# A change to a kernel

A Trainium2 kernel in raw Bass. Each change is traced through the code before it is run; then its result is given, and at the end why.

## The inputs

The reference program's inputs, by name, type and shape:

~~~text
x: float32 [16, 512, 256]
adj: float32 [16, 512, 512]
L0_gnn_W: float32 [256, 256]
L0_gnn_b: float32 [256]
L1_gnn_W1: float32 [256, 256]
L1_gnn_b1: float32 [256]
L1_gnn_W2: float32 [256, 256]
L1_gnn_b2: float32 [256]
L1_gnn_W3: float32 [256, 256]
L1_gnn_b3: float32 [256]
~~~

## The kernel

This version passes the check below.

~~~python
from contextlib import ExitStack
import concourse.bass as bass
from concourse import mybir
ALU = mybir.AluOpType
ACT = mybir.ActivationFunctionType
F32 = mybir.dt.float32
F32R = mybir.dt.float32r
P = 128
RING = 3
DMA = 16
EPS = 1e-5
ONES = 2
H_ROW = 320
WARM = 18
def build(nc, xT, x, adjT, adj, w0, w123, b03, b12, out):
    NB = x.shape[0]
    T = x.shape[2]
    F = x.shape[3]
    KF = F // P
    N = T * P
    TURNS = (NB - 1) // RING
    assert NB == TURNS * RING + 1
    with ExitStack() as ctx:
        def sb(name, shape, dt):
            return ctx.enter_context(nc.sbuf_tensor(name, shape, dt))
        def sem(name):
            return ctx.enter_context(nc.semaphore(name))
        xT_raw = sb("xT_raw", [P, T, F], F32)
        x_raw = sb("x_raw", [P, T, F], F32)
        adj_raw = sb("adj_raw", [P, T, N], F32)
        adj_rows = sb("adj_rows", [P, T, N], F32)
        w_raw = sb("w_raw", [P, 4, KF, F], F32)
        b03_all = sb("b03_all", [P, 2 * F], F32)
        b0_all, b3_all = b03_all[:, 0:F], b03_all[:, F:2 * F]
        b12_col = sb("b12_col", [P, 16], F32)
        b1_col, b2_col = b12_col[:, 0:KF], b12_col[:, KF:2 * KF]
        zeros = sb("zeros", [P, F], F32R)
        eps_col = sb("eps_col", [P, 1], F32)
        sqrt_eps = sb("sqrt_eps", [P, 1], F32)
        def pair(name, shape):
            return sb(name + "_hi", shape, F32R), sb(name + "_lo", shape, F32R)
        w_both = sb("w_both", [P, 4, KF, 2, F], F32R)
        w_hi, w_lo = w_both[:, :, :, 0, :], w_both[:, :, :, 1, :]
        adj_hi, adj_lo = pair("adj", [P, RING, T, N])
        x1_hi, x1_lo = pair("x1", [P, T, F])
        s2_hi, s2_lo = pair("s2", [P, T, F])
        inv_rows = sb("inv_rows", [P, T], F32)
        std1 = sb("std1", [P, T], F32)
        xT_hi, xT_lo = pair("xT", [P, T, F])
        g_hi, g_lo = pair("g", [P, KF, N])
        x2_hi, x2_lo = pair("x2", [P, KF, N])
        x3_hi, x3_lo = pair("x3", [P, KF, N])
        s3_hi, s3_lo = pair("s3", [P, T, F])
        h_hi, h_lo = pair("h", [P, T, H_ROW])
        h_half = sb("h_half", [P, F], F32)
        s3_half = sb("s3_half", [P, F], F32)
        xb = sb("xb", [P, T, F], F32)
        v1 = sb("v1", [P, T, F], F32)
        x1 = sb("x1", [P, T, F], F32)
        x1b = sb("x1b", [P, RING, T, F], F32)
        v2 = sb("v2", [P, T, F], F32)
        y = sb("y", [P, T, F], F32)
        rows = sb("rows", [P, T], F32)
        stats1 = sb("stats1", [P, T, 6], F32)
        stats2 = sb("stats2", [P, T, 6], F32)
        moments1 = sb("moments1", [P, T, 2], F32)
        moments2 = sb("moments2", [P, T, 2], F32)
        std2 = sb("std2", [P, T], F32)
        rstd1 = sb("rstd1", [P, T], F32)
        rstd2 = sb("rstd2", [P, T], F32)
        bank_b = [ctx.enter_context(nc.psum_tensor(f"bank_b{j}", [P, 512], F32)) for j in range(T)]
        bank_a = [ctx.enter_context(nc.psum_tensor(f"bank_a{j}", [P, 512], F32)) for j in range(T)]
        w0_loaded = sem("w0_loaded")
        w123_loaded = sem("w123_loaded")
        b03_loaded = sem("b03_loaded")
        b12_loaded = sem("b12_loaded")
        xT1_loaded = sem("xT1_loaded")
        xT_loaded = sem("xT_loaded")
        x_loaded = sem("x_loaded")
        adj_loaded = [sem(f"adj_half{n}_loaded") for n in range(2)]
        adj1_loaded = [sem(f"adj1_half{n}_loaded") for n in range(2)]
        adj0_second_split = sem("adj0_second_split")
        x1_first_split = sem("x1_first_split")
        x1_loaded = sem("x1_loaded")
        rows_loaded = sem("rows_loaded")
        rows_ready = sem("rows_ready")
        inv_rows_ready = sem("inv_rows_ready")
        stored = sem("stored")
        eps_set = sem("eps_set")
        zeros_set = sem("zeros_set")
        ones_set = sem("ones_set")
        w_hi_ready = sem("w_hi_ready")
        w1_split = sem("w1_split")
        w_split = sem("w_split")
        w0_hi_ready = sem("w0_hi_ready")
        w0_split = sem("w0_split")
        xT_hi_ready = sem("xT_hi_ready")
        xT_split = sem("xT_split")
        adj_hi_ready = sem("adj_hi_ready")
        adj_split = sem("adj_split")
        xb_ready = sem("xb_ready")
        p0_done = sem("p0_done")
        p1_done = sem("p1_done")
        p2_done = sem("p2_done")
        p3_done = sem("p3_done")
        p4_done = sem("p4_done")
        p5_done = sem("p5_done")
        p6_done = sem("p6_done")
        p7_done = sem("p7_done")
        h_joined = sem("h_joined")
        s3_joined = sem("s3_joined")
        h_second_half = sem("h_second_half")
        s3_second_half = sem("s3_second_half")
        h_hi_ready = sem("h_hi_ready")
        h_split = sem("h_split")
        inv_ready = sem("inv_ready")
        v1_ready = sem("v1_ready")
        stats1_ready = sem("stats1_ready")
        moments1_ready = sem("moments1_ready")
        std1_ready = sem("std1_ready")
        rstd1_ready = sem("rstd1_ready")
        x1_ready = sem("x1_ready")
        x1b_ready = sem("x1b_ready")
        x1_hi_ready = sem("x1_hi_ready")
        x1_split = sem("x1_split")
        g_hi_ready = sem("g_hi_ready")
        g_split = sem("g_split")
        x2_hi_ready = sem("x2_hi_ready")
        x2_split = sem("x2_split")
        s2_hi_ready = sem("s2_hi_ready")
        s2_split = sem("s2_split")
        x3_hi_ready = sem("x3_hi_ready")
        x3_split = sem("x3_split")
        s3_hi_ready = sem("s3_hi_ready")
        s3_split = sem("s3_split")
        v2_ready = sem("v2_ready")
        stats2_ready = sem("stats2_ready")
        moments2_ready = sem("moments2_ready")
        std2_ready = sem("std2_ready")
        rstd2_ready = sem("rstd2_ready")
        y_ready = sem("y_ready")
        def at(batch, per, n):
            turn, r = batch
            return turn * (RING * per) + (r * per + n)
        def out_of(batch):
            return v1 if batch is LAST else y
        def before(batch, n=1):
            return batch[0], batch[1] - n
        def slot(batch):
            return batch[1] % RING
        FIRST, LAST = (0, 0), (TURNS - 1, RING)
        second = before(FIRST, -1)
        def three_passes(pe, acc, st, mv, start, stop):
            pe.matmul(acc, st[0], mv[0], start=start, stop=False)
            pe.matmul(acc, st[0], mv[1], start=False, stop=False)
            return pe.matmul(acc, st[1], mv[0], start=False, stop=stop)
        adj1_raw = adj_rows
        xT1_raw, x1_raw = y, v2
        def bank_g(batch):
            return bank_b[0:2] if batch is FIRST else bank_a[2:4]
        def bank_x2(batch):
            return bank_b[2:4] if batch is FIRST else bank_a[0:2]
        def bank_s2(batch):
            return bank_b if batch is FIRST else bank_a
        def bank_v1(batch):
            return bank_a if batch is second else bank_b
        s3_last_hi, s3_last_lo = h_hi[:, :, 0:F], h_lo[:, :, 0:F]
        block = ctx.enter_context(nc.Block())
        @block.sync
        def _(sp):
            sp.sem_inc(stored, DMA)
            def half_of(half, n):
                return slice(half * n // 2, (half + 1) * n // 2)
            sp.sem_inc(rows_ready, 2 * T)
            sp.dma_start(xT_raw[:, :, :], xT[0]).then_inc(xT_loaded, DMA)
            high = half_of(1, T)
            sp.dma_start(adj_raw[:, high, :], adjT[0, :, high, :]).then_inc(adj_loaded[1], DMA)
            sp.dma_start(b03_all[:, :], b03.partition_broadcast(P)).then_inc(b03_loaded, DMA)
            sp.dma_start(xT1_raw[:, :, :], xT[1]).then_inc(xT1_loaded, DMA)
            sp.dma_start(adj1_raw[:, high, :], adjT[1, :, high, :]).then_inc(adj1_loaded[1], DMA)
            sp.dma_start(w_raw[:, 1:4, :, :], w123).then_inc(w123_loaded, DMA)
            sp.dma_start(b12_col[:, 0:2 * KF], b12).then_inc(b12_loaded, DMA)
            def load(i):
                for half in range(2):
                    tiles = half_of(half, T)
                    sp.wait_ge(adj_split, i * T + ((half + 1) * T // 2 - T))
                    sp.dma_start(adj_raw[:, tiles, :], adjT[i, :, tiles, :]).then_inc(adj_loaded[half], DMA)
                sp.wait_ge(xT_split, i * 2)
                sp.dma_start(xT_raw[:, :, :], xT[i]).then_inc(xT_loaded, DMA)
                sp.wait_ge(xb_ready, i * T)
                sp.dma_start(x_raw[:, :, :], x[i]).then_inc(x_loaded, DMA)
                sp.wait_ge(rows_ready, i * T)
                sp.dma_start(adj_rows[:, :, :], adj[i]).then_inc(rows_loaded, DMA)
            with sp.Fori(2, NB) as i:
                load(i)
                sp.wait_ge(y_ready, (i - 1) * T)
                sp.dma_start(out[i - 2], y[:, :, :]).then_inc(stored, DMA)
            sp.wait_ge(y_ready, (NB - 1) * T)
            sp.dma_start(out[NB - 2], y[:, :, :]).then_inc(stored, DMA)
            for j in range(T):
                sp.wait_ge(y_ready, (NB - 1) * T + j + 1)
                sp.dma_start(out[NB - 1, :, j, :], out_of(LAST)[:, j, :]).then_inc(stored, DMA)
            sp.wait_ge(stored, (1 + NB - 1 + T) * DMA)
        @block.tensor
        def _(pe):
            def xw_product(done, bank, st, n, ready, side_by_side=False):
                for j in range(T):
                    ready(j)
                    for k in range(KF):
                        hi, lo = st[0](k, j), st[1](k, j)
                        mv = w_hi[:, n, k, :], w_lo[:, n, k, :]
                        if side_by_side and j == 0 and k == 0:
                            pe.matmul(bank[j][:, 0:2 * F], hi, w_both[:, n, k, :, :], start=True, stop=False)
                            mm = pe.matmul(bank[j][:, 0:F], lo, mv[0], start=False, stop=False)
                        else:
                            mm = three_passes(pe, bank[j][:, 0:F], (hi, lo), mv, k == 0, k == KF - 1)
                    mm.then_inc(done, 1)
            def columns(t):
                return lambda k, j: t[:, k, j * P:(j + 1) * P]
            def features(t):
                return lambda k, j: t[:, j, k * P:(k + 1) * P]
            def p0(nxt, reader, read, banks=bank_b):
                def ready(j):
                    if j % (T // 2) == 0:
                        pe.wait_ge(xT_split, at(nxt, 2, j // (T // 2) + 1))
                    if reader is not None:
                        pe.wait_ge(reader, at(read, T, j + 1))
                xw_product(p0_done, banks, (features(xT_hi), features(xT_lo)), 0, ready,
                           side_by_side=reader is not None)
            def warm_up():
                pe.wait_ge(zeros_set, 1)
                for _ in range(WARM):
                    pe.matmul(bank_a[T - 1][:, 0:F], zeros[:, 0:P], zeros[:, :], start=True, stop=True)
            def p0_first():
                for j in range(T):
                    half = j // (T // 2)
                    pe.wait_ge(xT_hi_ready, half + 1)
                    for k in range(KF):
                        pe.matmul(bank_b[j][:, 0:F], features(xT_hi)(k, j), w_hi[:, 0, k, :], start=k == 0, stop=False)
                    pe.wait_ge(w0_split, 1)
                    for k in range(KF):
                        pe.matmul(bank_b[j][:, 0:F], features(xT_hi)(k, j), w_lo[:, 0, k, :], start=False, stop=False)
                    pe.wait_ge(xT_split, half + 1)
                    for k in range(KF):
                        mm = pe.matmul(bank_b[j][:, 0:F], features(xT_lo)(k, j), w_hi[:, 0, k, :],
                                       start=False, stop=k == KF - 1)
                    mm.then_inc(p0_done, 1)
            def p1_first(tiles):
                for k in range(T):
                    pe.wait_ge(h_split, max(k + 1, len(tiles)))
                    if k == 1:
                        pe.wait_ge(adj0_second_split, 1)
                    else:
                        pe.wait_ge(adj_split, k + 1)
                    for j in tiles:
                        cols = slice(j * P, (j + 1) * P)
                        mm = three_passes(pe, bank_b[j][:, 0:F + ONES],
                                          (adj_hi[:, 0, k, cols], adj_lo[:, 0, k, cols]),
                                          (h_hi[:, k, 0:F + ONES], h_lo[:, k, 0:F + ONES]), k == 0, k == T - 1)
                        if k == T - 1:
                            mm.then_inc(p1_done, 1)
            def p2_first(tiles):
                for k in tiles:
                    if k < T - 1:
                        pe.wait_ge(x1_first_split, k + 1)
                    else:
                        pe.wait_ge(x1_split, T)
                    for f in range(KF):
                        cols = slice(f * P, (f + 1) * P)
                        mm = three_passes(pe, bank_g(FIRST)[f][:, :], (x1_hi[:, k, cols], x1_lo[:, k, cols]),
                                          (adj_hi[:, 0, k, :], adj_lo[:, 0, k, :]), k == 0, k == T - 1)
                        if k == T - 1:
                            mm.then_inc(p2_done, 1)
            def p1(new, tiles=range(T)):
                if new is not second:
                    pe.wait_ge(h_split, at(new, T, T))
                    pe.wait_ge(adj_split, at(new, T, T))
                s = slot(new)
                width = F + ONES if new is second else F
                for j in tiles:
                    cols = slice(j * P, (j + 1) * P)
                    for k in range(T):
                        if new is second and j == 0:
                            pe.wait_ge(h_split, at(new, T, k + 1))
                            pe.wait_ge(adj_split, at(new, T, k + 1))
                        mm = three_passes(pe, bank_v1(new)[j][:, 0:width],
                                          (adj_hi[:, s, k, cols], adj_lo[:, s, k, cols]),
                                          (h_hi[:, k, 0:width], h_lo[:, k, 0:width]), k == 0, k == T - 1)
                    mm.then_inc(p1_done, 1)
            def adj_product_T(batch, done, banks, st, split):
                s = slot(batch)
                for f in range(KF):
                    cols = slice(f * P, (f + 1) * P)
                    for k in range(T):
                        if f == 0:
                            pe.wait_ge(split, at(batch, T, k + 1))
                        mm = three_passes(pe, banks[f][:, :], (st[0][:, k, cols], st[1][:, k, cols]),
                                          (adj_hi[:, s, k, :], adj_lo[:, s, k, :]), k == 0, k == T - 1)
                    mm.then_inc(done, 1)
            def p2(new):
                adj_product_T(new, p2_done, bank_a[2:4], (x1_hi, x1_lo), x1_split)
            def p3(new):
                pe.wait_ge(g_split, at(new, KF, KF))
                for f in range(KF):
                    cols = slice(f * P, (f + 1) * P)
                    for k in range(KF):
                        mm = three_passes(pe, bank_x2(new)[f][:, :], (w_hi[:, 1, k, cols], w_lo[:, 1, k, cols]),
                                          (g_hi[:, k, :], g_lo[:, k, :]), k == 0, k == KF - 1)
                    mm.then_inc(p3_done, 1)
            def p4(old):
                pe.wait_ge(x2_split, at(old, KF, KF))
                xw_product(p4_done, bank_s2(old), (columns(x2_hi), columns(x2_lo)), 2, lambda j: None)
            def p5(old):
                adj_product_T(old, p5_done, bank_a[0:2], (s2_hi, s2_lo), s2_split)
            def p6(old, reader, read):
                def ready(j):
                    pe.wait_ge(reader, at(read, T, j + 1))
                pe.wait_ge(x3_split, at(old, KF, KF))
                xw_product(p6_done, bank_b, (columns(x3_hi), columns(x3_lo)), 3, ready, side_by_side=True)
            def p6_last(old):
                for k in range(KF):
                    pe.wait_ge(x3_split, at(LAST, KF, k + 1))
                    for j in range(T):
                        cols = slice(j * P, (j + 1) * P)
                        if k == 0 and j < T // 2:
                            pe.wait_ge(v2_ready, at(old, T, j + 1))
                        mm = three_passes(pe, bank_b[j][:, 0:F], (x3_hi[:, k, cols], x3_lo[:, k, cols]),
                                          (w_hi[:, 3, k, :], w_lo[:, 3, k, :]), k == 0, k == KF - 1)
                        if k == KF - 1:
                            mm.then_inc(p6_done, 1)
            def p7(old, tiles=range(T), banks=bank_b):
                pe.wait_ge(s3_split, at(old, T, T))
                hi, lo = (s3_last_hi, s3_last_lo) if old is LAST else (s3_hi, s3_lo)
                s = slot(old)
                for j in tiles:
                    cols = slice(j * P, (j + 1) * P)
                    for k in range(T):
                        mm = three_passes(pe, banks[j][:, 0:F],
                                          (adj_hi[:, s, k, cols], adj_lo[:, s, k, cols]),
                                          (hi[:, k, :], lo[:, k, :]), k == 0, k == T - 1)
                    mm.then_inc(p7_done, 1)
            def step(new):
                old, nxt = before(new), before(new, -1)
                p5(old)
                p2(new)
                p6(old, v1_ready, new)
                p3(new)
                p7(old)
                p0(nxt, v2_ready, old)
                p4(new)
                p1(nxt)
            warm_up()
            pe.wait_ge(w0_hi_ready, 1)
            p0_first()
            pe.wait_ge(ones_set, 2 * T)
            p1_first(range(0, T // 2))
            for j in range(T // 2, T):
                p1_first(range(j, j + 1))
            p2_first(range(0, 1))
            p0(second, None, None, bank_a)
            p2_first(range(1, T))
            p1(second, range(0, 1))
            pe.wait_ge(w1_split, 1)
            p3(FIRST)
            p1(second, range(1, 3))
            pe.wait_ge(w_split, 2)
            p4(FIRST)
            p1(second, range(3, T))
            with pe.Fori(0, TURNS - 1) as turn:
                for r in range(1, RING + 1):
                    step((turn, r))
            for r in range(1, RING):
                step((TURNS - 1, r))
            old = before(LAST)
            p5(old)
            p2(LAST)
            p6(old, v1_ready, LAST)
            p3(LAST)
            p7(old, range(0, 2))
            p4(LAST)
            p5(LAST)
            p7(old, range(2, 3), bank_a)
            p6_last(old)
            p7(old, range(3, T), bank_a)
            p7(LAST)
        @block.scalar
        def _(act):
            def copy_hi(dst, src):
                return act.activation(dst, src, ACT.Copy)
            def split_w(n):
                act.wait_ge(w123_loaded, DMA)
                copy_hi(w_hi[:, n, :, :], w_raw[:, n, :, :]).then_inc(w_hi_ready, 1)
            def split_xT(nxt, half):
                tiles = slice(half * T // 2, (half + 1) * T // 2)
                if nxt is second:
                    act.wait_ge(xT1_loaded, DMA)
                elif nxt is FIRST:
                    act.wait_ge(xT_loaded, DMA)
                else:
                    act.wait_ge(xT_loaded, at(nxt, DMA, 0))
                if nxt is not FIRST:
                    act.wait_ge(p0_done, at(nxt, T, 0))
                raw = xT1_raw if nxt is second else xT_raw
                copy_hi(xT_hi[:, tiles, :], raw[:, tiles, :]).then_inc(xT_hi_ready, 1)
            def split_adj(nxt, k):
                if k % (T // 2) == 0:
                    if nxt is FIRST:
                        act.wait_ge(adj_loaded[k // (T // 2)], DMA)
                    elif nxt is second:
                        act.wait_ge(adj1_loaded[k // (T // 2)], DMA)
                    else:
                        act.wait_ge(adj_loaded[k // (T // 2)], at(nxt, DMA, 0))
                raw = adj1_raw if nxt is second else adj_raw
                copy_hi(adj_hi[:, slot(nxt), k, :], raw[:, k, :]).then_inc(adj_hi_ready, 1)
            def row_sum(nxt, j):
                if j == 0:
                    act.wait_ge(rows_loaded, at(nxt, DMA, -DMA))
                act.activation(adj_rows[:, j, :], adj_rows[:, j, :], ACT.Copy,
                               accum_out=rows[:, j:j + 1]).then_inc(rows_ready, 1)
            def h(new, banks=bank_b, tiles=range(T)):
                for j in tiles:
                    if j == 0 and new is not FIRST and new is not second:
                        act.wait_ge(p0_done, at(new, T, 1))
                        act.activation(h_half[:, :], banks[0][:, F:2 * F], ACT.Copy).then_inc(h_second_half, 1)
                        act.wait_ge(h_joined, at(new, 1, -1))
                    else:
                        act.wait_ge(p0_done, at(new, T, j + 1))
                    copy_hi(h_hi[:, j, 0:F], banks[j][:, 0:F]).then_inc(h_hi_ready, 1)
            def s2(old):
                for j in range(T):
                    act.wait_ge(p4_done, at(old, T, j + 1))
                    copy_hi(s2_hi[:, j, :], bank_s2(old)[j][:, 0:F]).then_inc(s2_hi_ready, 1)
            def s3(old):
                hi = s3_last_hi if old is LAST else s3_hi
                for j in range(T):
                    if j == 0 and old is not LAST:
                        act.wait_ge(p6_done, at(old, T, 1))
                        act.activation(s3_half[:, :], bank_b[0][:, F:2 * F], ACT.Copy).then_inc(s3_second_half, 1)
                        act.wait_ge(s3_joined, at(old, 1, 1))
                    else:
                        act.wait_ge(p6_done, at(old, T, j + 1))
                    copy_hi(hi[:, j, :], bank_b[j][:, 0:F]).then_inc(s3_hi_ready, 1)
            def std_1(new, j):
                act.wait_ge(moments1_ready, at(new, T, j + 1))
                act.activation(std1[:, j:j + 1], moments1[:, j, 1:2], ACT.Sqrt,
                               bias=eps_col[:, :]).then_inc(std1_ready, 1)
            def x1_split_hi(new, j):
                act.wait_ge(x1_ready, at(new, T, j + 1))
                copy_hi(x1_hi[:, j, :], x1[:, j, :]).then_inc(x1_hi_ready, 1)
            def norm1(new, ahead, turns=range(T + 1)):
                for j in turns:
                    if j < T:
                        std_1(new, j)
                    if j >= 1:
                        x1_split_hi(new, j - 1)
                        if ahead is not None:
                            split_adj(ahead, j - 1)
            def g(new, f):
                act.wait_ge(p2_done, at(new, KF, f + 1))
                copy_hi(g_hi[:, f, :], bank_g(new)[f][:, :]).then_inc(g_hi_ready, 1)
            def relu_split(done, batch, f, bank, bias, hi, ready):
                act.wait_ge(done, at(batch, KF, f + 1))
                act.activation(hi[:, f, :], bank[:, :], ACT.Relu, bias=bias[:, f:f + 1])
                act.activation(bank[:, :], bank[:, :], ACT.Relu,
                               bias=bias[:, f:f + 1]).then_inc(ready, 1)
            def x2(new, f):
                if f == 0 and new is not FIRST:
                    act.wait_ge(x3_split, at(before(new), KF, KF))
                relu_split(p3_done, new, f, bank_x2(new)[f], b1_col, x2_hi, x2_hi_ready)
            def x3(old, f):
                if f == 0:
                    act.wait_ge(x2_split, at(old, KF, KF))
                relu_split(p5_done, old, f, bank_a[f], b2_col, x3_hi, x3_hi_ready)
            def norm2(old, tiles=range(T), nxt=None):
                for j in tiles:
                    act.wait_ge(moments2_ready, at(old, T, j + 1))
                    act.activation(std2[:, j:j + 1], moments2[:, j, 1:2], ACT.Sqrt,
                                   bias=eps_col[:, :]).then_inc(std2_ready, 1)
                    if nxt is not None:
                        row_sum(nxt, j)
            def step(new, last=False, ahead=True):
                old, nxt = before(new), before(new, -1)
                x3(old, 0)
                x3(old, 1)
                g(new, 0)
                if not last:
                    split_xT(nxt, 0)
                    split_xT(nxt, 1)
                g(new, 1)
                s3(old)
                x2(new, 0)
                x2(new, 1)
                if not last:
                    norm2(old, nxt=nxt)
                    h(nxt)
                    s2(new)
                    norm1(nxt, before(new, -2) if ahead else None)
            low = slice(0, T // 2)
            act.dma_start(w_raw[:, 0, :, :], w0).then_inc(w0_loaded, DMA)
            act.dma_start(adj_raw[:, low, :], adjT[0, :, low, :]).then_inc(adj_loaded[0], DMA)
            act.wait_ge(eps_set, 1)
            act.activation(sqrt_eps[:, :], eps_col[:, :], ACT.Sqrt)
            act.dma_start(x_raw[:, :, :], x[0]).then_inc(x_loaded, DMA)
            act.dma_start(adj1_raw[:, low, :], adjT[1, :, low, :]).then_inc(adj1_loaded[0], DMA)
            act.dma_start(x1_raw[:, :, :], x[1]).then_inc(x1_loaded, DMA)
            split_xT(FIRST, 0)
            split_xT(FIRST, 1)
            h(FIRST, tiles=range(0, 1))
            split_adj(FIRST, 0)
            h(FIRST, tiles=range(1, 2))
            split_adj(FIRST, 1)
            h(FIRST, tiles=range(2, T))
            split_adj(FIRST, 2)
            split_adj(FIRST, 3)
            split_adj(second, 0)
            split_xT(second, 0)
            std_1(FIRST, 0)
            split_xT(second, 1)
            x1_split_hi(FIRST, 0)
            std_1(FIRST, 1)
            split_adj(second, 1)
            x1_split_hi(FIRST, 1)
            std_1(FIRST, 2)
            split_adj(second, 2)
            h(second, bank_a, range(0, 2))
            x1_split_hi(FIRST, 2)
            std_1(FIRST, 3)
            split_adj(second, 3)
            h(second, bank_a, range(2, T))
            x1_split_hi(FIRST, 3)
            split_w(1)
            g(FIRST, 0)
            g(FIRST, 1)
            norm1(second, None, range(0, 1))
            split_w(2)
            split_w(3)
            act.wait_ge(b12_loaded, DMA)
            x2(FIRST, 0)
            x2(FIRST, 1)
            third = before(second, -1)
            norm1(second, third, range(1, 2))
            s2(FIRST)
            norm1(second, third, range(2, T + 1))
            with act.Fori(0, TURNS - 1) as turn:
                for r in range(1, RING + 1):
                    step((turn, r))
            for r in range(1, RING + 1):
                step((TURNS - 1, r), last=r == RING, ahead=r < RING - 1)
            norm2(before(LAST), range(0, 2))
            s2(LAST)
            x3(LAST, 0)
            x3(LAST, 1)
            norm2(before(LAST), range(2, 3))
            s3(LAST)
            norm2(before(LAST), range(3, T))
            norm2(LAST)
        @block.vector
        def _(dve):
            def sub_hi(lo, full, hi):
                return dve.tensor_tensor(lo, full, hi.bitcast(F32), ALU.subtract)
            def split_xT(nxt, half):
                tiles = slice(half * T // 2, (half + 1) * T // 2)
                dve.wait_ge(xT_hi_ready, at(nxt, 2, half + 1))
                raw = xT1_raw if nxt is second else xT_raw
                sub_hi(xT_lo[:, tiles, :], raw[:, tiles, :], xT_hi[:, tiles, :]).then_inc(xT_split, 1)
            def split_adj0(k, counts=1):
                dve.wait_ge(adj_hi_ready, k + 1)
                sub_hi(adj_lo[:, 0, k, :], adj_raw[:, k, :], adj_hi[:, 0, k, :]).then_inc(adj_split, counts)
            def split_w1():
                dve.wait_ge(w_hi_ready, 1)
                sub_hi(w_lo[:, 1, :, :], w_raw[:, 1, :, :], w_hi[:, 1, :, :]).then_inc(w1_split, 1)
            def join(bank, half):
                return dve.tensor_tensor(bank[:, 0:F], bank[:, 0:F], half[:, :], ALU.add)
            def h(new, banks=bank_b, tiles=range(T)):
                if new is not FIRST and new is not second:
                    dve.wait_ge(h_second_half, at(new, 1, -1))
                    join(banks[0], h_half).then_inc(h_joined, 1)
                for j in tiles:
                    dve.wait_ge(h_hi_ready, at(new, T, j + 1))
                    sub_hi(h_lo[:, j, 0:F], banks[j][:, 0:F], h_hi[:, j, 0:F]).then_inc(h_split, 1)
            def s2(old):
                for j in range(T):
                    dve.wait_ge(s2_hi_ready, at(old, T, j + 1))
                    sub_hi(s2_lo[:, j, :], bank_s2(old)[j][:, 0:F], s2_hi[:, j, :]).then_inc(s2_split, 1)
            def s3(old):
                hi, lo = (s3_last_hi, s3_last_lo) if old is LAST else (s3_hi, s3_lo)
                if old is not LAST:
                    dve.wait_ge(s3_second_half, at(old, 1, 1))
                    join(bank_b[0], s3_half).then_inc(s3_joined, 1)
                for j in range(T):
                    dve.wait_ge(s3_hi_ready, at(old, T, j + 1))
                    sub_hi(lo[:, j, :], bank_b[j][:, 0:F], hi[:, j, :]).then_inc(s3_split, 1)
            def norm1(new, turns=range(T + 2)):
                from_columns = new is FIRST or new is second
                for j in turns:
                    a, b, c = j, j - 1, j - 2
                    if a == 0 and not from_columns:
                        dve.wait_ge(rows_ready, at(new, T, T))
                        dve.reciprocal(inv_rows[:, :], rows[:, :]).then_inc(inv_rows_ready, 1)
                    if a < T:
                        dve.wait_ge(p1_done, at(new, T, a + 1))
                        if from_columns:
                            dve.reciprocal(inv_rows[:, a:a + 1], bank_v1(new)[a][:, F:F + 1]).then_inc(inv_ready, 1)
                    if 0 <= b < T:
                        dve.wait_ge(std1_ready, at(new, T, b + 1))
                        dve.reciprocal(rstd1[:, b:b + 1], std1[:, b:b + 1]).then_inc(rstd1_ready, 1)
                    if a < T:
                        dve.wait_ge(xb_ready, at(new, T, a + 1))
                        if from_columns:
                            dve.wait_ge(inv_ready, at(new, T, a + 1))
                        elif a == 0:
                            dve.wait_ge(inv_rows_ready, at(new, 1, -1))
                        dve.scalar_tensor_tensor(v1[:, a, :], bank_v1(new)[a][:, 0:F], inv_rows[:, a:a + 1], xb[:, a, :],
                                                 ALU.mult, ALU.add).then_inc(v1_ready, 1)
                    if 0 <= b < T:
                        if new is not FIRST:
                            dve.wait_ge(x1b_ready, at(new, T, b + 1 - T))
                        dve.wait_ge(rstd1_ready, at(new, T, b + 1))
                        dve.tensor_scalar(x1[:, b, :], v1[:, b, :], moments1[:, b, 0:1], rstd1[:, b:b + 1],
                                          ALU.subtract, ALU.mult).then_inc(x1_ready, 1)
                    if a < T:
                        dve.wait_ge(v1_ready, at(new, T, a + 1))
                        dve.bn_stats(stats1[:, a, :], v1[:, a, :]).then_inc(stats1_ready, 1)
                    if 0 <= c < T and (new is not FIRST or c == T - 1):
                        dve.wait_ge(x1_hi_ready, at(new, T, c + 1))
                        sub_hi(x1_lo[:, c, :], x1[:, c, :], x1_hi[:, c, :]).then_inc(x1_split, T if new is FIRST else 1)
                    if a < T:
                        dve.wait_ge(eps_set, 1)
                        dve.wait_ge(stats1_ready, at(new, T, a + 1))
                        dve.bn_aggr(moments1[:, a, :], stats1[:, a, :]).then_inc(moments1_ready, 1)
            def g(new, f):
                dve.wait_ge(g_hi_ready, at(new, KF, f + 1))
                sub_hi(g_lo[:, f, :], bank_g(new)[f][:, :], g_hi[:, f, :]).then_inc(g_split, 1)
            def x2(new, f):
                dve.wait_ge(x2_hi_ready, at(new, KF, f + 1))
                sub_hi(x2_lo[:, f, :], bank_x2(new)[f][:, :], x2_hi[:, f, :]).then_inc(x2_split, 1)
            def x3(old, f):
                dve.wait_ge(x3_hi_ready, at(old, KF, f + 1))
                sub_hi(x3_lo[:, f, :], bank_a[f][:, :], x3_hi[:, f, :]).then_inc(x3_split, 1)
            def norm2(old, turns=range(T + 1), banks=bank_b):
                for j in turns:
                    a, b = j, j - 1
                    if a == 0:
                        dve.wait_ge(x1b_ready, at(old, T, T))
                    if a < T:
                        dve.wait_ge(p7_done, at(old, T, a + 1))
                        dve.tensor_tensor(v2[:, a, :], banks[a][:, 0:F], x1b[:, slot(old), a, :],
                                          ALU.add).then_inc(v2_ready, 1)
                    if b >= 0:
                        dve.wait_ge(std2_ready, at(old, T, b + 1))
                        dve.reciprocal(rstd2[:, b:b + 1], std2[:, b:b + 1]).then_inc(rstd2_ready, 1)
                    if a < T:
                        dve.wait_ge(v2_ready, at(old, T, a + 1))
                        dve.bn_stats(stats2[:, a, :], v2[:, a, :]).then_inc(stats2_ready, 1)
                    if b >= 0:
                        if b == 0 and old is not LAST:
                            dve.wait_ge(stored, at(old, DMA, DMA))
                        dve.wait_ge(rstd2_ready, at(old, T, b + 1))
                        dve.tensor_scalar(out_of(old)[:, b, :], v2[:, b, :], moments2[:, b, 0:1], rstd2[:, b:b + 1],
                                          ALU.subtract, ALU.mult).then_inc(y_ready, 1)
                    if a < T:
                        dve.wait_ge(eps_set, 1)
                        dve.wait_ge(stats2_ready, at(old, T, a + 1))
                        dve.bn_aggr(moments2[:, a, :], stats2[:, a, :]).then_inc(moments2_ready, 1)
            def step(new, last=False):
                old, nxt = before(new), before(new, -1)
                x3(old, 0)
                x3(old, 1)
                g(new, 0)
                g(new, 1)
                s3(old)
                x2(new, 0)
                x2(new, 1)
                if not last:
                    norm2(old)
                    h(nxt)
                    s2(new)
                    norm1(nxt)
            dve.memset(zeros[:, :].bitcast(F32), 0.0).then_inc(zeros_set, 1)
            dve.memset(eps_col[:, :], EPS).then_inc(eps_set, 1)
            for j in range(T):
                dve.memset(h_hi[:, j, F:F + ONES].bitcast(F32), 1.0).then_inc(ones_set, 1)
                dve.memset(h_lo[:, j, F:F + ONES].bitcast(F32), 0.0).then_inc(ones_set, 1)
            dve.wait_ge(w0_loaded, DMA)
            dve.tensor_copy(w_hi[:, 0, :, :], w_raw[:, 0, :, :]).then_inc(w0_hi_ready, 1)
            dve.wait_ge(w0_hi_ready, 1)
            sub_hi(w_lo[:, 0, :, :], w_raw[:, 0, :, :], w_hi[:, 0, :, :]).then_inc(w0_split, 1)
            split_xT(FIRST, 0)
            split_xT(FIRST, 1)
            h(FIRST, tiles=range(0, 1))
            split_adj0(0)
            h(FIRST, tiles=range(1, T))
            split_adj0(2, counts=2)
            split_adj0(3)
            norm1(FIRST)
            h(second, bank_a)
            split_w1()
            norm1(second, range(0, 1))
            g(FIRST, 0)
            g(FIRST, 1)
            norm1(second, range(1, 2))
            x2(FIRST, 0)
            x2(FIRST, 1)
            norm1(second, range(2, 3))
            s2(FIRST)
            norm1(second, range(3, T + 2))
            with dve.Fori(0, TURNS - 1) as turn:
                for r in range(1, RING + 1):
                    step((turn, r))
            for r in range(1, RING + 1):
                step((TURNS - 1, r), last=r == RING)
            norm2(before(LAST), range(0, 2))
            s2(LAST)
            x3(LAST, 0)
            x3(LAST, 1)
            norm2(before(LAST), range(2, 3), bank_a)
            s3(LAST)
            norm2(before(LAST), range(3, T + 1), bank_a)
            norm2(LAST)
        @block.gpsimd
        def _(pool):
            def add_b0(batch, tiles=range(T)):
                if batch is FIRST:
                    pool.wait_ge(x_loaded, DMA)
                elif batch is second:
                    pool.wait_ge(x1_loaded, DMA)
                else:
                    pool.wait_ge(x_loaded, at(batch, DMA, 0))
                raw = x1_raw if batch is second else x_raw
                for j in tiles:
                    if batch is not FIRST:
                        pool.wait_ge(v1_ready, at(batch, T, j + 1 - T))
                    pool.tensor_tensor(xb[:, j, :], raw[:, j, :], b0_all[:, :], ALU.add).then_inc(xb_ready, 1)
            def add_b3(batch, tiles=range(T)):
                for j in tiles:
                    pool.wait_ge(x1_ready, at(batch, T, j + 1))
                    pool.tensor_tensor(x1b[:, slot(batch), j, :], x1[:, j, :], b3_all[:, :],
                                       ALU.add).then_inc(x1b_ready, 1)
            def split_w(n):
                pool.wait_ge(w_hi_ready, n)
                pool.tensor_tensor(w_lo[:, n, :, :], w_raw[:, n, :, :], w_hi[:, n, :, :].bitcast(F32),
                                   ALU.subtract).then_inc(w_split, 1)
            def split_xT1(half):
                tiles = slice(half * T // 2, (half + 1) * T // 2)
                pool.wait_ge(xT_split, 2)
                pool.wait_ge(xT_hi_ready, 2 + half + 1)
                pool.tensor_tensor(xT_lo[:, tiles, :], xT1_raw[:, tiles, :], xT_hi[:, tiles, :].bitcast(F32),
                                   ALU.subtract).then_inc(xT_split, 1)
            def split_x1_first(j):
                pool.wait_ge(x1_hi_ready, j + 1)
                pool.tensor_tensor(x1_lo[:, j, :], x1[:, j, :], x1_hi[:, j, :].bitcast(F32),
                                   ALU.subtract).then_inc(x1_first_split, 1)
            def split_adj(nxt, tiles=range(T)):
                s = slot(nxt)
                raw = adj1_raw if nxt is second else adj_raw
                for k in tiles:
                    pool.wait_ge(adj_hi_ready, at(nxt, T, k + 1))
                    pool.tensor_tensor(adj_lo[:, s, k, :], raw[:, k, :], adj_hi[:, s, k, :].bitcast(F32),
                                       ALU.subtract).then_inc(adj_split, 1)
            def split_xT(nxt):
                for half in range(2):
                    tiles = slice(half * T // 2, (half + 1) * T // 2)
                    pool.wait_ge(xT_hi_ready, at(nxt, 2, half + 1))
                    pool.tensor_tensor(xT_lo[:, tiles, :], xT_raw[:, tiles, :], xT_hi[:, tiles, :].bitcast(F32),
                                       ALU.subtract).then_inc(xT_split, 1)
            def step(new):
                nxt = before(new, -1)
                pool.wait_ge(x1_split, at(new, T, T))
                split_adj(nxt)
                split_xT(nxt)
                add_b0(nxt)
                add_b3(new)
            pool.wait_ge(adj_hi_ready, 2)
            pool.tensor_tensor(adj_lo[:, 0, 1, :], adj_raw[:, 1, :], adj_hi[:, 0, 1, :].bitcast(F32),
                               ALU.subtract).then_inc(adj0_second_split, 1)
            pool.wait_ge(b03_loaded, DMA)
            add_b0(FIRST)
            split_xT1(0)
            split_x1_first(0)
            split_xT1(1)
            split_x1_first(1)
            pool.wait_ge(adj_split, T)
            split_adj(second, range(0, 1))
            split_x1_first(2)
            split_adj(second, range(1, T))
            add_b0(second, range(0, 1))
            add_b0(second, range(1, T))
            add_b3(FIRST, range(0, 2))
            split_w(2)
            add_b3(FIRST, range(2, T))
            split_w(3)
            pool.wait_ge(xT_split, 2 * 2)
            pool.wait_ge(adj_split, 2 * T)
            with pool.Fori(0, TURNS - 1) as turn:
                for r in range(1, RING + 1):
                    step((turn, r))
            for r in range(1, RING):
                step((TURNS - 1, r))
            add_b3(LAST)
def kernel(**inputs):
    import numpy as np
    import concourse.bacc as bacc
    from concourse.bass_utils import run_bass_kernel_spmd
    x = np.asarray(inputs["x"])
    adj = np.asarray(inputs["adj"])
    NB, N, F = x.shape
    T, KF = N // P, F // P
    arrays = {
        "xT": x.reshape(NB, P, T, KF, P).transpose(0, 4, 2, 3, 1).reshape(NB, P, T, F),
        "x": x.reshape(NB, P, T, F),
        "adjT": adj.reshape(NB, P, T, P, T).transpose(0, 3, 4, 2, 1).reshape(NB, P, T, N),
        "adj": adj.reshape(NB, P, T, N),
    }
    w = [np.asarray(inputs[name]).reshape(KF, P, F).transpose(1, 0, 2)
         for name in ("L0_gnn_W", "L1_gnn_W1", "L1_gnn_W2", "L1_gnn_W3")]
    arrays["w0"] = w[0]
    arrays["w123"] = np.stack(w[1:], axis=1)
    arrays["b03"] = np.concatenate([np.asarray(inputs["L0_gnn_b"]), np.asarray(inputs["L1_gnn_b3"])])
    arrays["b12"] = np.concatenate([np.asarray(inputs["L1_gnn_b1"]).reshape(KF, P).T,
                                    np.asarray(inputs["L1_gnn_b2"]).reshape(KF, P).T], axis=1)
    arrays = {f"in_{k}": np.ascontiguousarray(a) for k, a in arrays.items()}
    nc = bacc.Bacc("TRN2", target_bir_lowering=False, num_devices=1)
    args = [nc.dram_tensor(k, a.shape, mybir.dt.from_np(a.dtype), kind="ExternalInput").ap()
            for k, a in arrays.items()]
    y = nc.dram_tensor("out_y", (NB, P, T, F), F32, kind="ExternalOutput").ap()
    build(nc, *args, y)
    r = run_bass_kernel_spmd(nc, [arrays], core_ids=[0])
    return r.results[0]["out_y"].reshape(NB, N, F)
~~~

## The check

Each version is built for the chip and then run in the instruction-level simulator with its race detector on. The run must end, and the outputs must be finite and agree with the reference within bounds. A version can fail by a data race, a semaphore race, a deadlock, NaN or inf, wrong values, a read of memory that it has not written, or a refusal by the build. The simulator fills memory that was never written with NaN and refuses most reads of bytes that still belong to an earlier tile.

## Change 1, to the kernel above

~~~diff
--- before.py
+++ after.py
@@ -173,11 +173,11 @@
                 return slice(half * n // 2, (half + 1) * n // 2)
             sp.sem_inc(rows_ready, 2 * T)
             sp.dma_start(xT_raw[:, :, :], xT[0]).then_inc(xT_loaded, DMA)
-            high = half_of(1, T)
-            sp.dma_start(adj_raw[:, high, :], adjT[0, :, high, :]).then_inc(adj_loaded[1], DMA)
+            low = half_of(0, T)
+            sp.dma_start(adj_raw[:, low, :], adjT[0, :, low, :]).then_inc(adj_loaded[0], DMA)
             sp.dma_start(b03_all[:, :], b03.partition_broadcast(P)).then_inc(b03_loaded, DMA)
-            sp.dma_start(xT1_raw[:, :, :], xT[1]).then_inc(xT1_loaded, DMA)
-            sp.dma_start(adj1_raw[:, high, :], adjT[1, :, high, :]).then_inc(adj1_loaded[1], DMA)
+            sp.dma_start(adj1_raw[:, low, :], adjT[1, :, low, :]).then_inc(adj1_loaded[0], DMA)
+            sp.dma_start(x1_raw[:, :, :], x[1]).then_inc(x1_loaded, DMA)
             sp.dma_start(w_raw[:, 1:4, :, :], w123).then_inc(w123_loaded, DMA)
             sp.dma_start(b12_col[:, 0:2 * KF], b12).then_inc(b12_loaded, DMA)
             def load(i):
@@ -352,13 +352,11 @@
             warm_up()
             pe.wait_ge(w0_hi_ready, 1)
             p0_first()
+            p0(second, None, None, bank_a)
             pe.wait_ge(ones_set, 2 * T)
-            p1_first(range(0, T // 2))
-            for j in range(T // 2, T):
+            for j in range(T):
                 p1_first(range(j, j + 1))
-            p2_first(range(0, 1))
-            p0(second, None, None, bank_a)
-            p2_first(range(1, T))
+            p2_first(range(0, T))
             p1(second, range(0, 1))
             pe.wait_ge(w1_split, 1)
             p3(FIRST)
@@ -495,38 +493,34 @@
                     h(nxt)
                     s2(new)
                     norm1(nxt, before(new, -2) if ahead else None)
-            low = slice(0, T // 2)
+            high = slice(T // 2, T)
             act.dma_start(w_raw[:, 0, :, :], w0).then_inc(w0_loaded, DMA)
-            act.dma_start(adj_raw[:, low, :], adjT[0, :, low, :]).then_inc(adj_loaded[0], DMA)
+            act.dma_start(xT1_raw[:, :, :], xT[1]).then_inc(xT1_loaded, DMA)
             act.wait_ge(eps_set, 1)
             act.activation(sqrt_eps[:, :], eps_col[:, :], ACT.Sqrt)
+            act.dma_start(adj_raw[:, high, :], adjT[0, :, high, :]).then_inc(adj_loaded[1], DMA)
             act.dma_start(x_raw[:, :, :], x[0]).then_inc(x_loaded, DMA)
-            act.dma_start(adj1_raw[:, low, :], adjT[1, :, low, :]).then_inc(adj1_loaded[0], DMA)
-            act.dma_start(x1_raw[:, :, :], x[1]).then_inc(x1_loaded, DMA)
+            act.dma_start(adj1_raw[:, high, :], adjT[1, :, high, :]).then_inc(adj1_loaded[1], DMA)
             split_xT(FIRST, 0)
             split_xT(FIRST, 1)
             h(FIRST, tiles=range(0, 1))
-            split_adj(FIRST, 0)
-            h(FIRST, tiles=range(1, 2))
-            split_adj(FIRST, 1)
-            h(FIRST, tiles=range(2, T))
-            split_adj(FIRST, 2)
-            split_adj(FIRST, 3)
+            split_xT(second, 0)
+            split_xT(second, 1)
+            h(FIRST, tiles=range(1, T))
+            for k in range(T):
+                split_adj(FIRST, k)
+            h(second, bank_a)
             split_adj(second, 0)
-            split_xT(second, 0)
             std_1(FIRST, 0)
-            split_xT(second, 1)
             x1_split_hi(FIRST, 0)
+            split_adj(second, 1)
             std_1(FIRST, 1)
-            split_adj(second, 1)
             x1_split_hi(FIRST, 1)
+            split_adj(second, 2)
             std_1(FIRST, 2)
-            split_adj(second, 2)
-            h(second, bank_a, range(0, 2))
             x1_split_hi(FIRST, 2)
+            split_adj(second, 3)
             std_1(FIRST, 3)
-            split_adj(second, 3)
-            h(second, bank_a, range(2, T))
             x1_split_hi(FIRST, 3)
             split_w(1)
             g(FIRST, 0)
@@ -688,12 +682,15 @@
             split_xT(FIRST, 0)
             split_xT(FIRST, 1)
             h(FIRST, tiles=range(0, 1))
+            split_xT(second, 0)
+            split_xT(second, 1)
+            h(FIRST, tiles=range(1, T))
             split_adj0(0)
-            h(FIRST, tiles=range(1, T))
             split_adj0(2, counts=2)
             split_adj0(3)
-            norm1(FIRST)
+            norm1(FIRST, range(0, 3))
             h(second, bank_a)
+            norm1(FIRST, range(3, T + 2))
             split_w1()
             norm1(second, range(0, 1))
             g(FIRST, 0)
@@ -740,12 +737,6 @@
                 pool.wait_ge(w_hi_ready, n)
                 pool.tensor_tensor(w_lo[:, n, :, :], w_raw[:, n, :, :], w_hi[:, n, :, :].bitcast(F32),
                                    ALU.subtract).then_inc(w_split, 1)
-            def split_xT1(half):
-                tiles = slice(half * T // 2, (half + 1) * T // 2)
-                pool.wait_ge(xT_split, 2)
-                pool.wait_ge(xT_hi_ready, 2 + half + 1)
-                pool.tensor_tensor(xT_lo[:, tiles, :], xT1_raw[:, tiles, :], xT_hi[:, tiles, :].bitcast(F32),
-                                   ALU.subtract).then_inc(xT_split, 1)
             def split_x1_first(j):
                 pool.wait_ge(x1_hi_ready, j + 1)
                 pool.tensor_tensor(x1_lo[:, j, :], x1[:, j, :], x1_hi[:, j, :].bitcast(F32),
@@ -775,14 +766,14 @@
                                ALU.subtract).then_inc(adj0_second_split, 1)
             pool.wait_ge(b03_loaded, DMA)
             add_b0(FIRST)
-            split_xT1(0)
-            split_x1_first(0)
-            split_xT1(1)
-            split_x1_first(1)
             pool.wait_ge(adj_split, T)
             split_adj(second, range(0, 1))
+            split_x1_first(0)
+            split_adj(second, range(1, 2))
+            split_x1_first(1)
+            split_adj(second, range(2, 3))
             split_x1_first(2)
-            split_adj(second, range(1, T))
+            split_adj(second, range(3, T))
             add_b0(second, range(0, 1))
             add_b0(second, range(1, T))
             add_b3(FIRST, range(0, 2))
~~~

### Trace

1. The diff, hunk by hunk.
- SP head: SP now loads the low half of `adj_raw` (`adj_loaded[0]`), the low half of `adj1_raw` (`adj1_loaded[0]`) and `x1_raw` (`x1_loaded`). The high halves and `xT1_raw` leave this queue.
- PE: `p0(second, None, None, bank_a)` moves from inside `p2_first` to before `ones_set` and all of `p1_first`. `p1_first` runs one tile at a time, and `p2_first` runs in one call.
- ACT: it takes the `xT1_raw` and high-half loads. `split_xT(second, ..)` moves between `h(FIRST)` tiles 0 and 1..3, the four `split_adj(FIRST, k)` follow, and `h(second, bank_a)` becomes one call before `std_1(FIRST, 0)`.
- DVE: it takes `split_xT(second, ..)`. `norm1(FIRST)` is cut at turn 3, with `h(second, bank_a)` in between.
- Pool: `split_xT1` is removed, and `split_x1_first` is interleaved with `split_adj(second, ..)`.

2. Loads. Does each semaphore still have one producer before each wait? For batch 0, `adj_loaded[0]` gets 16 from SP and `adj_loaded[1]` gets 16 from ACT. `split_adj` waits on index k // 2, so k=0,1 take low and k=2,3 take high. `adj1_loaded` follows the same pattern. The first reload is `load(2)`: it waits for `adj_split` 6 and then 8, so both halves of batch 0 are consumed before 16 more arrive. `adj_rows`, which is `adj1_raw`, is reloaded after the same queue has passed `adj_split` 8. This closes, and the name `low` is still defined in SP before its use.

3. `xT_split` and `xT_lo`. DVE now makes all four early increments. ACT's `split_xT(second, 0)` waits for `p0_done` at(second, 4, 0) = 4, meaning all of `p0_first` is complete. It then raises `xT_hi_ready` to 3, which DVE awaits before writing `xT_lo`. The old reads of both xT parts by PE are therefore ordered. Pool's later increments come after `pool.wait_ge(xT_split, 2 * 2)`, so they cannot mix with DVE's. Removing the Pool block drops its wait on `xT_split` 2, which DVE program order replaces, since DVE made those increments itself.

4. PE's early `p0(second)`. At j=0 it waits for `xT_split` 3 and at j=2 for 4. It writes `bank_a[0..3]`; only `warm_up` wrote there before (bank 3), on the same engine. `p0_done` goes 5, 6, 7, 8 on matmuls that PE issues before any `p1_first` matmul. Is there a circular wait? ACT reaches `split_xT(second)` after `h(FIRST)` tile 0, which needs only `p0_done` 1, and DVE reaches its half after `h_hi_ready` 1. There is no cycle.

5. `p1_first` one tile at a time. For j=0, k=0 it waits for `h_split` 1, and bank_b[0] has been read by both ACT and DVE by then. By k=3 `h_split` is 4, so banks 1..3 are free before j=1 starts. `adj_split` counts 1, then 3 (counts=2), then 4, with `adj0_second_split` for k=1. Those waits match the loop.

6. What orders the overwrite of `h_hi`? There is one copy of `h_hi`, holding batch 0 and then batch 1. The batch-0 readers are the `p1_first` matmuls: `(h_hi[:, k, 0:F + ONES], h_lo[:, k, 0:F + ONES])` for every j and k. The batch-1 writer is ACT's `copy_hi(h_hi[:, j, 0:F], banks[j][:, 0:F])` in `h(second, bank_a)`. For `second` its only wait is `act.wait_ge(p0_done, at(new, T, j + 1))`, with values 5, 6, 7, 8.

Before the change `p0(second)` stood behind every `p1_first` on PE, so `p0_done` 5 implied that those reads were over; the Trainium skill states that matmuls start and complete in program order. After the change the four increments come before the first `p1_first` matmul, so the wait says nothing about those reads.

7. Does another ACT wait cover it? Immediately before `h(second, bank_a)` ACT runs `h(FIRST, 1..3)` (`p0_done` up to 4) and `split_adj(FIRST, 0..3)` (`adj_loaded`). None of these concerns `p1_done`. The first ACT wait that depends on `p1_first` is `std_1(FIRST, 0)` on `moments1_ready`, and it comes after `h(second)`.

PE needs `adj_split` 3 and 4 for k=2,3, and those come from DVE after ACT's splits of k=2,3, which are the instructions just ahead of `h(second)`. So ACT can write `h_hi[:, 0, 0:256]` (F = 256 if KF is 2) while `p1_first` for j=0..3 is still to read tile 0. Nothing orders write and reads, on any schedule.

8. A second reader of the same bytes: DVE's `h(FIRST, tiles=range(1, T))` reads `h_hi[:, 1, 0:F]` in `sub_hi`. It follows `split_xT(second)` on DVE, so `p0_done` 6 does not imply it is done. ACT's write of tile 1 for `second` has no wait on `h_split` either. This is another unordered pair, though less likely to overlap in time.

9. `h_lo`. DVE's `h(second)` follows `norm1(FIRST, range(0, 3))`, whose turns a=0,1,2 wait for `p1_done` 1, 2, 3. The j=3 group of `p1_first` reads all `h_lo` tiles and finishes at `p1_done` 4, which is awaited only in turn 3, after `h(second)`. So `h_lo` is overwritten without order against the j=3 matmuls as well.

10. Remaining places. Could this hang? DVE turn 1 needs `std1_ready` 1, and ACT gets there after `h(second)`, which depends only on PE's early `p0`. DVE's `h(second)` needs `h_hi_ready` 8, already issued by ACT. Pool's `split_adj(second, ..)` lies before each `split_x1_first(j)`, and ACT issues its `split_adj(second, k)` in matching order. No cycle appears. `p2_first` k=0 writes `bank_b[0:2]` after `x1_first_split` 1, which follows the `v1` read of bank 1 in DVE order.

11. Weighing. The run would proceed, but batch 1's `h_hi` replaces batch 0's with no ordering against `p1_first`. That pair is unordered on every schedule and is met early, before any output exists. The `h_lo` overlap is met later. Wrong values for batch 0 would follow if the run continued, but the race detector should speak first. The forecast is a data race on `h_hi` between ACT's write and PE's reads.

Verdict before the run: it fails with a data race (chance of passing: 3 in 100).

### Result

The version failed with a data race.

~~~text
RaceCondition: Single-core race (core 0)
WRITE(h_hi) without proper synchronization with prior op READ(h_hi) which is DVE instruction #18, but this WRITE is only synchronized with DVE instructions through #16.
Prior Instruction I-2717 : DVE TensorTensor wait:S[h_hi_ready]>=2 out=[dt.float32r@h_lo_set+320:[[1280, 128], [1, 256]]] in=[dt.float32@bank_b1_set:[[512, 128], [1, 256]], dt.float32@h_hi_set+320:[[1280, 128], [1, 256]]] op=AluOpType.subtract  update:S[h_split]++1
Current Instruction I-2033 : ACT Activation wait:S[p0_done]>=6 out=[dt.float32r@h_hi_set+320:[[1280, 128], [1, 256]]] in=[dt.float32@bank_a1_set:[[512, 128], [1, 256]], 0, 1, 0] func=ActivationFunctionType.Copy  update:S[h_hi_ready]++1
~~~

## Trying a fix

Step 8 found this pair: ACT I-2033 waits `p0_done` 6 and writes tile 1 of `h_hi`, unordered with DVE #18, I-2717. Steps 6 and 9 hold too. One ACT wait for `p1_done` T before `h(second, bank_a)` orders all three, the last through `h_hi_ready`.

~~~diff
--- before.py
+++ after.py
@@ -510,4 +510,5 @@
             for k in range(T):
                 split_adj(FIRST, k)
+            act.wait_ge(p1_done, T)
             h(second, bank_a)
             split_adj(second, 0)
~~~

`p1_done` 4 follows every `p1_first` matmul, and PE issues the last ones after `h_split` 4, so DVE's reads of `h_hi` are over too. DVE writes `h_lo` only after `h_hi_ready` 5 to 8. The new risk is a circular wait, but `p1_first` needs only `h_split`, `adj_split` and `adj0_second_split`, all fed by work ahead of the new wait. A hidden fault elsewhere in the reordering remains the smaller risk. Chance of passing: 92 in 100.

The patched version passed the check.

The pass bears out the cure: by the code, the one wait orders the three reuses. The patched version was run in the simulator only, not on a chip. "needs only `h_split`, `adj_split` and `adj0_second_split`" omits `ones_set`, raised by DVE's early memsets. ACT's `h(second)` no longer overlaps `p1_first`, and `std_1(FIRST, 0)` waits behind it. Wait and call could also stand just after `std_1(FIRST, 0)`.

## Why change 1 failed

A wait for a semaphore count orders a reuse by itself only if every earlier reader of the buffer is ordered before an increment that the wait must count. This comes from the code's program order and waits. In the starting kernel `p0(second)` followed every `p1_first` on PE, which had waited for `h_split` 4, so `p0_done` covered both engines' reads.

A chip would be exposed too: the Trainium skill's architecture page calls unsynchronised access by independent engines a real hazard.

The trace in hindsight. The verdict was right: a data race on `h_hi`. Steps 6, 8 and 9 hold, and step 8 had the exact pair that was reported. Step 11 is false in naming the reported pair, "between ACT's write and PE's reads"; the reader named is DVE. Step 8's "less likely to overlap in time" set that pair below PE's, although the detector judges by missing synchronisation. PE's reads are unordered by the code, but the message does not show them. The failing run does not settle step 10's hang check; the patched version ran to its end with one wait more.

To carry over. When a producer stage is moved ahead of the stage that consumes the previous batch, check every wait on the moved stage's semaphore that also guarded reuse of a single-copy buffer. Count what that semaphore value still implies for each reader on each engine.
